# A change to a kernel

A Trainium2 kernel in raw Bass. Each change is traced through the code before it is run; then its result is given, and at the end why.

## The inputs

From the reference program:

~~~python
kernel_name = 'mk_conv_attn_hybrid_d2_conv_nhwc512_r4_12e8d4'
~~~

The reference program's inputs, by name, type and shape:

~~~text
x: float32 [8, 16, 16, 128]
L0_conv_Wf: float32 [128, 16]
L0_conv_bf: float32 [16]
L0_conv_Wg: float32 [128, 16]
L0_conv_bg: float32 [16]
L0_conv_Wh: float32 [128, 16]
L0_conv_bh: float32 [16]
L0_conv_Wv: float32 [16, 128]
L0_conv_bv: float32 [128]
L0_conv_gamma: float32 []
L1_attn_v: float32 [128, 1]
L1_attn_W1: float32 [128, 128]
L1_attn_W2: float32 [128, 128]
L1_attn_W3: float32 [128, 128]
L1_ffn_Wr: float32 [8, 128]
L1_ffn_br: float32 [8]
L1_ffn_W1: float32 [8, 128, 256]
L1_ffn_b1: float32 [8, 256]
L1_ffn_W2: float32 [8, 256, 128]
L1_ffn_b2: float32 [8, 128]
~~~

## The kernel

This version passes the check below.

~~~python
from contextlib import ExitStack
import numpy as np
import concourse.bass as bass
from concourse import mybir
F32 = mybir.dt.float32
BF16 = mybir.dt.bfloat16
F16 = mybir.dt.float16
I32 = mybir.dt.int32
U32 = mybir.dt.uint32
ALU = mybir.AluOpType
ACT = mybir.ActivationFunctionType
AX_X = mybir.AxisListType.X
P = 128
B = 8
S = 256
D = 128
DH = 16
WIN = 5
OLD = WIN - 1
HALF = S // P
TS = 16
TILES = S // TS
E = 8
HID = 256
HH = HID // P
UNITS = E * HH
LEAD = 7
ACC_LAG = 11
W5 = WIN * B
W4 = OLD * B
HCOLS = (S + WIN) * B
STG = (TS + WIN) * B
B2_STEP = 14
EPS = 1e-5
WS = 64.0
NODES = 64
NODE_H = (np.log(22.0) - np.log(1e-8)) / (NODES - 1)
def node_constants():
    a = np.exp(np.log(1e-8) + NODE_H * np.arange(NODES)).astype(np.float32)
    h = np.float32(NODE_H)
    return a, h, float(np.sum(float(h) * np.tanh(a.astype(np.float64))))
def shape_constants():
    a, h, _ = node_constants()
    c = np.zeros((P, 2 * P + 1 + E + W4), np.float32)
    c[:, 0:P] = np.eye(P)
    c[0:NODES, P:2 * P] = h * np.float32(WS)
    c[NODES, P:2 * P] = 1.0
    c[0:NODES, 2 * P] = a / 2
    c[:, 2 * P + 1:2 * P + 1 + E] = np.arange(E)
    for j in range(OLD):
        c[:, 2 * P + 1 + E + j * B:2 * P + 1 + E + (j + 1) * B] = -np.log(OLD - j) * WS
    return c
def build(nc, x, Wf, bf, Wg, bg, Wh, bh, Wv, bv, gamma, v, W1, W2, W3, Wr, br, F1, b1, F2, b2, consts, out):
    K0 = node_constants()[2]
    x_tok_dram = x.rearrange("b h w c -> b (h w) c").rearrange("b (u p) c -> p (b u) c", p=P)
    out_dram = out.rearrange("b h w c -> b (h w) c")
    with ExitStack() as ctx:
        def sb(name, shape, dt=F32):
            return ctx.enter_context(nc.sbuf_tensor(name, shape, dt))
        def pair(name, shape, dt=F32):
            return [sb(f"{name}{i}", shape, dt) for i in range(2)]
        def sem(name):
            return ctx.enter_context(nc.semaphore(name))
        bank = [ctx.enter_context(nc.psum_tensor(f"bank{i}", [P, 512], F32)) for i in range(8)]
        cst = sb("cst", [P, 2 * P + 1 + E + W4])
        ident = cst[:, 0:P]
        fold_w = cst[:, P:2 * P]
        half_nodes = cst[0:NODES, 2 * P:2 * P + 1]
        iota8 = cst[:, 2 * P + 1:2 * P + 1 + E]
        g_init = cst[:, 2 * P + 1 + E:]
        w1 = sb("w1", [P, D])
        w2 = sb("w2", [P, D])
        w3 = sb("w3", [P, D])
        w13 = sb("w13", [P, D])
        vcol = sb("vcol", [P, 1])
        vrep = sb("vrep", [P, P])
        def parts(name, n):
            return [sb(f"{name}_{i}", [P, n], F16) for i in range(2)]
        w2p, w3p, w13p, vp, nvp, wrp = (parts(n, P if n != "wrp" else E) for n in ("w2p", "w3p", "w13p", "vp", "nvp", "wrp"))
        f1p = parts("f1p", E * HID)
        f1s = sb("f1s", [P, E * HID])
        wfg = sb("wfg", [P, 48])
        wh = sb("wh", [P, DH])
        bfg = sb("bfg", [48, 1])
        bhc = sb("bhc", [DH, 1])
        gam = sb("gam", [DH, 1])
        wv = sb("wv", [DH, P])
        bvc = sb("bvc", [P, 1])
        wr_rows = sb("wr_rows", [E, D])
        wrT = sb("wrT", [P, E])
        brb = sb("brb", [P, E])
        f1 = sb("f1", [P, E, HID])
        f2 = sb("f2", [P, UNITS, D])
        b1_rows = sb("b1_rows", [UNITS, P])
        b1T = sb("b1T", [P, UNITS])
        b2s = sb("b2s", [E, D])
        neghalf = sb("neghalf", [P, HALF])
        x_tok = sb("x_tok", [P, B * HALF, D])
        xT = sb("xT", [P, B, S])
        fT = sb("fT", [DH, B, S])
        gT = sb("gT", [DH, B, S])
        hh = sb("hh", [P, B * HALF, DH])
        nmax = pair("nmax", [P, HALF])
        esum = pair("esum", [P, HALF])
        rsum = pair("rsum", [P, HALF])
        prob = pair("prob", [P, HALF, S])
        probT = pair("probT", [P, HALF, S])
        ctxT = pair("ctxT", [DH, S])
        t1T = sb("t1T", [P, S, B])
        bst = pair("bst", [P, HALF, 6])
        bmv = pair("bmv", [P, HALF, 2])
        bve = pair("bve", [P, HALF])
        brs = pair("brs", [P, HALF])
        bnm = pair("bnm", [P, HALF])
        hn = pair("hn", [P, HALF, D])
        hT = sb("hT", [P, S + WIN, B])
        hp = [sb(f"hp{i}", [P, S + WIN, B], F16) for i in range(2)]
        hst = pair("hst", [P, STG])
        hpst = [pair(f"hpst{i}_", [P, STG], F16) for i in range(2)]
        Tf = pair("Tf", [P, W5])
        Tp = [pair(f"Tp{i}_", [P, W5], F16) for i in range(2)]
        th = pair("th", [P, W5, 2])
        GF = pair("GF", [P, W4])
        Z = pair("Z", [NODES, W4])
        DE = pair("DE", [P, W5, 2])
        CC = pair("CC", [P, W5 + B, 2])
        C16 = pair("C16", [P, B, 2], F16)
        R2 = pair("R2", [P, B], F16)
        yh = sb("yh", [P, B])
        ybuf = pair("ybuf", [P, TS, B])
        t2T = sb("t2T", [P, B, TS])
        acc = pair("acc", [P, D])
        mst = sb("mst", [P, 6])
        mmv = sb("mmv", [P, 2])
        mve = sb("mve", [P, 1])
        mrs = sb("mrs", [P, 1])
        xn = sb("xn", [P, D])
        xnT = [pair(f"xnT{i}_", [P, P], F16) for i in range(2)]
        lg = sb("lg", [P, E])
        top = sb("top", [P, 8])
        topi = sb("topi", [P, 8], U32)
        topf = sb("topf", [P, 8])
        mask0 = sb("mask0", [P, E])
        mask = sb("mask", [P, E])
        dl = sb("dl", [P, E])
        ul = sb("ul", [P, E])
        rl = sb("rl", [P, E])
        el = sb("el", [P, E])
        es = sb("es", [P, 1])
        ers = sb("ers", [P, 1])
        rprob = sb("rprob", [P, E])
        r2 = sb("r2", [P, E])
        comb = pair("comb", [P, E])
        combT = sb("combT", [E, P])
        hid = pair("hid", [P, P])
        psA = bank[0:2]
        psS = bank[2:4]
        psH = bank[4]
        psO = bank[5:7]
        psT = bank[7]
        def hidden(k, u):
            return (psA if k >= TILES and u % 2 else [psH] * 2)[0][:, 0:P]
        ld_cst, ld_w, ld_attn, ld_bias, ld_ffn = (sem(n) for n in ("ld_cst", "ld_w", "ld_attn", "ld_bias", "ld_ffn"))
        ld_x = [sem(f"ld_x{g}") for g in range(4)]
        prep = sem("prep")
        pads, init = sem("pads"), sem("init")
        xt_ps, xt_sb, xt_sb_act, fg_ps, f_sb, g_sb, hh_ps, hh_sb = (
            sem(n) for n in ("xt_ps", "xt_sb", "xt_sb_act", "fg_ps", "f_sb", "g_sb", "hh_ps", "hh_sb"))
        wt_ps, wt_sb = sem("wt_ps"), sem("wt_sb")
        sc_ps, mx_done, exp_done, rs_done, pn_done = (sem(n) for n in ("sc_ps", "mx_done", "exp_done", "rs_done", "pn_done"))
        pt_ps, pt_sb, cx_ps, cx_sb, o_ps, t1_done = (sem(n) for n in ("pt_ps", "pt_sb", "cx_ps", "cx_sb", "o_ps", "t1_done"))
        tk_ps, bst_done, bmv_done, bve_done, brs_done, bnm_done = (
            sem(n) for n in ("tk_ps", "bst_done", "bmv_done", "bve_done", "brs_done", "bnm_done"))
        hn_done, ht_ps, ht_done = sem("hn_done"), sem("ht_ps"), sem("ht_done")
        hst_loaded = sem("hst_loaded")
        hpst_loaded = [sem(f"hpst_loaded{i}") for i in range(2)]
        h1_done, h2_done = sem("h1_done"), sem("h2_done")
        split, fsplit = sem("split"), sem("fsplit")
        projected = sem("projected")
        t1_ready = sem("t1_ready")
        tf_ready = sem("tf_ready")
        t2_ready = sem("t2_ready")
        score_ready = sem("score_ready")
        th_ready = sem("th_ready")
        crit_ready = sem("crit_ready")
        z_ready = sem("z_ready")
        r1_ready = sem("r1_ready")
        r2_ready = sem("r2_ready")
        g_ready = sem("g_ready")
        f_ready = sem("f_ready")
        y_ready = sem("y_ready")
        yh_ready = sem("yh_ready")
        c_ready = sem("c_ready")
        d_ready = sem("d_ready")
        e_ready = sem("e_ready")
        t2_done, tok_ps, copied, stats, aggr, ve_done, rstd_done, xn_done, xn_ps, xnT_done, xnT2_done, lg_ps = (
            sem(n) for n in ("t2_done", "tok_ps", "copied", "stats", "aggr", "ve_done", "rstd_done", "xn_done",
                             "xn_ps", "xnT_done", "xnT2_done", "lg_ps"))
        lg_done, top_done, topi_done, topf_done, m0_done, mask_done, dl_done, ul_done, rl_done, r2_done, el_done = (
            sem(n) for n in ("lg_done", "top_done", "topi_done", "topf_done", "m0_done", "mask_done", "dl_done",
                             "ul_done", "rl_done", "r2_done", "el_done"))
        es_done, ers_done, comb_done, ct_ps, ct_done, b2_ps, b2_done = (
            sem(n) for n in ("es_done", "ers_done", "comb_done", "ct_ps", "ct_done", "b2_ps", "b2_done"))
        prob_done = sem("prob_done")
        up_ps, gelu_done = sem("up_ps"), sem("gelu_done")
        down_ps, acc_done = sem("down_ps"), sem("acc_done")
        stored = sem("stored")
        SPLITS = 4 * 2 + 2 + 2
        block = ctx.enter_context(nc.Block())
        def bc(ap, n=WIN):
            return ap.unsqueeze(1).to_broadcast([P, n, B])
        def in5(ap):
            return ap.rearrange("p (w b) -> p w b", b=B)
        def over_tiles(eng, tile):
            for k in range(2):
                tile(k, TS * k, TS, True)
            with eng.Fori(0, (TILES - 2) // 2) as p:
                base = p * (2 * TS)
                tile(2, base + 2 * TS, TS, True)
                tile(3, base + 3 * TS, TS, True)
            tile(TILES, TS * TILES, TS, False)
            tile(TILES + 1, TS * (TILES + 1), ACC_LAG, False)
        def experts_step(k, base, i, last):
            j, jb = k - 1, base - TS
            j2, jb2 = k - 2, base - 2 * TS
            has, has2 = j >= 0 and not last, j2 >= 0
            unit = expert = None
            if i >= LEAD and has:
                unit = (j % 2, jb, i - LEAD)
            if i < LEAD and has2:
                unit = (j2 % 2, jb2, i - LEAD + UNITS)
            if i >= ACC_LAG and (i - ACC_LAG) % 2 == 0 and has:
                expert = (j % 2, jb, (i - ACC_LAG) // 2)
            if i < ACC_LAG and (i - ACC_LAG) % 2 == 0 and has2 and (i + TS - ACC_LAG) // 2 < E:
                expert = (j2 % 2, jb2, (i + TS - ACC_LAG) // 2)
            return ((j % 2, jb) if has else None), unit, expert
        @block.sync
        def _(sp):
            sp.dma_start(cst[:, :], consts).then_inc(ld_cst, 16)
            for g in range(4):
                sp.dma_start(x_tok[:, 4 * g:4 * g + 4, :], x_tok_dram[:, 4 * g:4 * g + 4, :]).then_inc(ld_x[g], 16)
            for dst, src in ((w1[:, :], W1), (w2[:, :], W2), (w3[:, :], W3), (vcol[:, :], v)):
                sp.dma_start(dst, src).then_inc(ld_w, 16)
            sp.dma_start(brb[:, :], br.partition_broadcast(P)).then_inc(ld_ffn, 16)
            sp.dma_start(wr_rows[:, :], Wr).then_inc(ld_ffn, 16)
            sp.dma_start(b1_rows[:, :], b1.rearrange("e (u p) -> (e u) p", p=P)).then_inc(ld_ffn, 16)
            sp.dma_start(b2s[:, :], b2).then_inc(ld_ffn, 16)
            sp.dma_start(f1[:, :, :], F1.rearrange("e d h -> d e h")).then_inc(ld_ffn, 16)
            sp.dma_start(f2[:, :, :], F2.rearrange("e (u p) d -> p (e u) d", p=P)).then_inc(ld_ffn, 16)
            staged = [(hT, hst, hst_loaded)] + [(hp[i], hpst[i], hpst_loaded[i]) for i in range(2)]
            def load(m, base):
                for src, dst, done in staged:
                    flat = src[:, :, :].rearrange("p t b -> p (t b)")
                    sp.dma_start(dst[m % 2][:, :], flat[:, bass.ds(base * B, STG)]).then_inc(done, 16)
            def reload(m, base):
                sp.wait_ge(th_ready, base - TS + 1)
                load(m, base)
            def store(j, base):
                end = base + TS
                sp.wait_ge(acc_done, end)
                sp.wait_ge(b2_done, end)
                sp.dma_start(out_dram[:, bass.ds(base, TS), :], acc[j % 2][:, :]).then_inc(stored, 16)
            sp.wait_ge(ht_done, B)
            sp.wait_ge(pads, 3)
            sp.wait_ge(h2_done, B)
            load(2, 2 * TS)
            for _, _, done in staged:
                sp.wait_ge(done, 16)
            load(3, 3 * TS)
            with sp.Fori(0, (TILES - 4) // 2) as p:
                base = p * (2 * TS)
                for j in range(2):
                    store(j, base + j * TS)
                    reload(j, base + (j + 4) * TS)
            for j in range(TILES - 4, TILES):
                store(j, j * TS)
            sp.wait_ge(stored, (TILES + 1) * TS)
        @block.gpsimd
        def _(pool):
            for t in [hT] + hp:
                pool.memset(t[:, S:S + WIN, :], 0.0).then_inc(pads, 1)
            pool.memset(neghalf[:, :], -0.5).then_inc(pads, 1)
            pool.dma_start(bhc[:, :], bh.rearrange("(p o) -> p o", o=1)).then_inc(ld_bias, 16)
            pool.dma_start(bvc[:, :], bv.rearrange("(p o) -> p o", o=1)).then_inc(ld_bias, 16)
            pool.dma_start(gam[:, :], gamma.partition_broadcast(DH)).then_inc(ld_bias, 16)
            pool.memset(acc[1][:, :], 0.0).then_inc(stored, TS)
            pool.wait_ge(pads, 4)
            for b in range(B):
                pool.wait_ge(bve_done, b + 1)
                pool.tensor_tensor(brs[b % 2][:, :], bve[b % 2][:, :], neghalf[:, :], ALU.pow).then_inc(brs_done, 1)
            pool.tensor_scalar(f1s[:, :], f1[:, :, :].rearrange("p e h -> p (e h)"), WS, None, ALU.mult).then_inc(fsplit, 1)
            pool.wait_ge(fsplit, 1)
            pool.tensor_copy(f1p[0][:, :], f1s[:, :]).then_inc(fsplit, 1)
            pool.wait_ge(fsplit, 2)
            pool.tensor_tensor(f1p[1][:, :], f1s[:, :], f1p[0][:, :], ALU.subtract).then_inc(fsplit, 1)
            def tile(k, base, steps, chain):
                early, _, _ = experts_step(k, base, 0, k > TILES)
                if early:
                    par, jb = early
                    pool.wait_ge(y_ready, jb + TS)
                    t1 = t1T[:, :, :].rearrange("p t b -> p (t b)")[:, bass.ds(jb * B, TS * B)]
                    pool.tensor_tensor(t2T[:, :, :].rearrange("p b t -> p t b"), in5(t1), ybuf[par][:, :, :], ALU.add
                                       ).then_inc(t2_done, TS)
                    pool.wait_ge(ve_done, jb + TS)
                    pool.tensor_tensor(mrs[:, :], mve[:, :], neghalf[:, 0:1], ALU.pow).then_inc(rstd_done, TS)
                    pool.wait_ge(rstd_done, jb + TS)
                    pool.wait_ge(copied, jb + TS)
                    pool.tensor_scalar(xn[:, :], acc[par][:, :], mmv[:, 0:1], mrs[:, 0:1], ALU.subtract, ALU.mult
                                       ).then_inc(xn_done, TS)
                    pool.wait_ge(ers_done, jb + TS)
                    pool.tensor_scalar(rprob[:, :], el[:, :], ers[:, 0:1], None, ALU.mult).then_inc(prob_done, TS)
                    pool.wait_ge(mask_done, jb + TS)
                    pool.wait_ge(prob_done, jb + TS)
                    pool.tensor_tensor(comb[par][:, :], rprob[:, :], mask[:, :], ALU.mult).then_inc(comb_done, TS)
            over_tiles(pool, tile)
        @block.scalar
        def _(act):
            act.dma_start(wfg[:, 0:DH], Wf).then_inc(ld_attn, 16)
            act.dma_start(wfg[:, 32:32 + DH], Wg).then_inc(ld_attn, 16)
            act.dma_start(bfg[0:DH, :], bf.rearrange("(p o) -> p o", o=1)).then_inc(ld_attn, 16)
            act.dma_start(bfg[32:32 + DH, :], bg.rearrange("(p o) -> p o", o=1)).then_inc(ld_attn, 16)
            act.dma_start(wh[:, :], Wh).then_inc(ld_attn, 16)
            act.dma_start(wv[:, :], Wv).then_inc(ld_attn, 16)
            for g in (1, 3):
                act.wait_ge(xt_ps, g + 1)
                act.copy(xT[:, 2 * g:2 * g + 2, :].rearrange("p b s -> p (b s)"), bank[g][:, :]).then_inc(xt_sb_act, 1)
            def copy_g(c):
                act.wait_ge(ld_attn, 16 * 6)
                act.wait_ge(fg_ps, c + 1)
                act.activation(gT[:, 2 * c:2 * c + 2, :].rearrange("p b s -> p (b s)"), bank[6 + c % 2][32:32 + DH, :],
                               ACT.Identity, bias=bfg[32:32 + DH, 0:1]).then_inc(g_sb, 1)
            def copy_hh():
                act.wait_ge(hh_ps, 1)
                act.copy(hh[:, :, :].rearrange("p i d -> p (i d)"), bank[4][:, 0:B * HALF * DH]).then_inc(hh_sb, 1)
            def exp_rows(b):
                act.wait_ge(mx_done, b + 1)
                if b >= 2:
                    act.wait_ge(pt_ps, b - 1)
                for u in range(HALF):
                    act.activation(prob[b % 2][:, u, :], bank[b % 2][:, u * S:(u + 1) * S], ACT.Exp,
                                   bias=nmax[b % 2][:, u:u + 1], accum_out=esum[b % 2][:, u:u + 1]).then_inc(exp_done, 1)
            def copy_probT(b):
                act.wait_ge(pt_ps, b + 1)
                if b >= 2:
                    act.wait_ge(cx_ps, b - 1)
                act.copy(probT[b % 2][:, :, :].rearrange("p j n -> p (j n)"), bank[2 + b % 2][:, :]).then_inc(pt_sb, 1)
            def normalise(b):
                act.wait_ge(bnm_done, b + 1)
                act.wait_ge(brs_done, b + 1)
                if b >= 2:
                    act.wait_ge(ht_ps, b - 1)
                for u in range(HALF):
                    act.activation(hn[b % 2][:, u, :], bank[6][:, u * P:(u + 1) * P], ACT.Identity,
                                   bias=bnm[b % 2][:, u:u + 1], scale=brs[b % 2][:, u:u + 1]).then_inc(hn_done, 1)
            def copy_hT(b):
                act.wait_ge(ht_ps, b + 1)
                act.copy(hp[0][:, 0:S, b], bank[7][:, 0:S]).then_inc(h1_done, 1)
                act.copy(hT[:, 0:S, b], bank[7][:, 0:S]).then_inc(ht_done, 1)
            copy_g(0)
            for i in range(B + 4):
                if i < 3:
                    copy_g(i + 1)
                if i < B:
                    exp_rows(i)
                if i == B:
                    act.wait_ge(prep, 2)
                    act.activation(ul[:, :], vrep[:, 0:E], ACT.Gelu)
                if i == 1:
                    copy_hh()
                if 0 <= i - 1 < B:
                    copy_probT(i - 1)
                if 0 <= i - 4 < B:
                    copy_hT(i - 4)
                if 0 <= i - 3 < B:
                    normalise(i - 3)
            def tanh_of_item(p):
                act.activation(Tp[0][p][:, :], psA[p][:, 0:W5], ACT.Tanh, scale=1 / WS).then_inc(t1_ready, 1)
                act.activation(Tf[p][:, :], psA[p][:, 0:W5], ACT.Tanh, scale=1 / WS).then_inc(tf_ready, 1)
            act.wait_ge(projected, 1)
            tanh_of_item(1)
            act.wait_ge(z_ready, 1)
            act.activation(GF[1][0:NODES, :], Z[1][:, :], ACT.Tanh, bias=half_nodes, scale=half_nodes).then_inc(f_ready, 1)
            def tile(k, base, steps, chain):
                for i in range(steps):
                    first = k == 0 and i == 0
                    n = base + i
                    p = (i - 1) % 2
                    early, unit, _ = experts_step(k, base, i, k > TILES)
                    if chain and not first:
                        act.wait_ge(projected, n + 1)
                        tanh_of_item(p)
                    if early:
                        par, jb = early
                        if i == 4:
                            act.wait_ge(xn_ps, jb + TS)
                            act.copy(xnT[0][par][:, :], psT[:, 0:P]).then_inc(xnT_done, TS)
                        if i == 8:
                            act.wait_ge(dl_done, jb + TS)
                            act.activation(ul[:, :], dl[:, :], ACT.Tanh, scale=0.5).then_inc(ul_done, TS)
                    if chain and not first:
                        act.wait_ge(score_ready, n)
                        act.activation(th[p][:, 0:W4, 1], psS[p][:, 0:W4], ACT.Tanh, bias=-K0 / 2, scale=0.5 / WS
                                       ).then_inc(th_ready, 1)
                    if early and i == 1:
                        act.wait_ge(stats, jb + TS)
                        if k >= 2:
                            act.wait_ge(stored, jb)
                        act.copy(acc[par][:, :], psT[:, 0:P]).then_inc(copied, TS)
                    if early and i == 8:
                        act.wait_ge(ul_done, jb + TS)
                        act.activation(rl[:, :], ul[:, :], ACT.Identity, bias=1.0, scale=-1.0).then_inc(rl_done, TS)
                    if chain and not first:
                        act.wait_ge(z_ready, n + 1)
                        act.activation(GF[p][0:NODES, :], Z[p][:, :], ACT.Tanh, bias=half_nodes, scale=half_nodes).then_inc(f_ready, 1)
                    if unit:
                        jp, jb, u = unit
                        act.wait_ge(up_ps, jb + u + 1)
                        act.activation(hid[u % 2][:, :], hidden(k, u), ACT.Gelu, bias=b1T[:, u:u + 1], scale=1 / WS
                                       ).then_inc(gelu_done, 1)
            over_tiles(act, tile)
        @block.tensor
        def _(pe):
            pe.wait_ge(ld_cst, 16)
            for g in range(4):
                pe.wait_ge(ld_x[g], 16)
                for c in range(4):
                    mm = pe.transpose(bank[g][:, c * P:(c + 1) * P], x_tok[:, 4 * g + c, :], ident)
                mm.then_inc(xt_ps, 1)
            def project_fg(c):
                pe.wait_ge((xt_sb, xt_sb_act)[c % 2], c // 2 + 1)
                if c == 0:
                    pe.wait_ge(ld_attn, 16 * 6)
                    pe.wait_ge(prep, 1)
                if c >= 2:
                    pe.wait_ge(f_sb, c - 1)
                    pe.wait_ge(g_sb, c - 1)
                pe.matmul(bank[6 + c % 2][0:48, :], wfg[:, :], xT[:, 2 * c:2 * c + 2, :].rearrange("p b s -> p (b s)"),
                          start=True, stop=True).then_inc(fg_ps, 1)
            def project_h():
                pe.wait_ge(xt_sb, 2)
                pe.wait_ge(xt_sb_act, 2)
                for t in range(B * HALF):
                    mm = pe.matmul(bank[4][:, t * DH:(t + 1) * DH],
                                   xT[:, t // HALF, (t % HALF) * P:(t % HALF + 1) * P], wh[:, :], start=True, stop=True)
                mm.then_inc(hh_ps, 1)
                pe.wait_ge(ld_ffn, 16 * 6)
                pe.transpose(bank[5][:, 0:E], wr_rows[:, :], ident[0:E, 0:E])
                pe.transpose(bank[5][:, 64:64 + UNITS], b1_rows[:, :], ident[0:UNITS, 0:UNITS]).then_inc(wt_ps, 1)
            def scores(b):
                pe.wait_ge(f_sb, b // 2 + 1)
                pe.wait_ge(g_sb, b // 2 + 1)
                if b < 2:
                    pe.wait_ge((xt_sb, xt_sb_act)[b], 1)
                if b >= 2:
                    pe.wait_ge(exp_done, 2 * (b - 1))
                for u in range(HALF):
                    mm = pe.matmul(bank[b % 2][:, u * S:(u + 1) * S], fT[:, b, u * P:(u + 1) * P], gT[:, b, :],
                                   start=True, stop=True)
                mm.then_inc(sc_ps, 1)
            def transpose_prob(b):
                pe.wait_ge(pn_done, b + 1)
                if b >= 2:
                    pe.wait_ge(pt_sb, b - 1)
                for j in range(HALF):
                    for u in range(HALF):
                        mm = pe.transpose(bank[2 + b % 2][:, j * S + u * P:j * S + (u + 1) * P],
                                          prob[b % 2][:, u, j * P:(j + 1) * P], ident)
                mm.then_inc(pt_ps, 1)
            def context(b):
                pe.wait_ge(pt_sb, b + 1)
                pe.wait_ge(hh_sb, 1)
                if b >= 1:
                    pe.wait_ge(cx_sb, b)
                for j in range(HALF):
                    mm = pe.matmul(bank[4][0:DH, 0:S], hh[:, HALF * b + j, :], probT[b % 2][:, j, :],
                                   start=(j == 0), stop=(j == HALF - 1))
                mm.then_inc(cx_ps, 1)
            def project_out(b):
                pe.wait_ge(cx_sb, b + 1)
                pe.wait_ge(wt_sb, 1)
                if b >= 1:
                    pe.wait_ge(t1_done, b)
                pe.matmul(bank[5][:, 0:S], wv[:, :], ctxT[b % 2][:, :], start=True, stop=True).then_inc(o_ps, 1)
            def transpose_t1(b):
                pe.wait_ge(t1_done, b + 1)
                if b >= 1:
                    pe.wait_ge(hn_done, 2 * b)
                    pe.wait_ge(bst_done, 2 * b)
                for u in range(HALF):
                    mm = pe.transpose(bank[6][:, u * P:(u + 1) * P], t1T[:, u * P:(u + 1) * P, b], ident)
                mm.then_inc(tk_ps, 1)
            def transpose_h(b):
                pe.wait_ge(hn_done, 2 * (b + 1))
                if b >= 1:
                    pe.wait_ge(ht_done, b)
                    pe.wait_ge(h2_done, b)
                for u in range(HALF):
                    mm = pe.transpose(bank[7][:, u * P:(u + 1) * P], hn[b % 2][:, u, :], ident)
                mm.then_inc(ht_ps, 1)
            project_fg(0)
            for i in range(B + 4):
                if i < 3:
                    project_fg(i + 1)
                if i < B:
                    scores(i)
                if 0 <= i - 3 < B:
                    transpose_t1(i - 3)
                if 0 <= i - 2 < B:
                    context(i - 2)
                if 0 <= i - 4 < B:
                    transpose_h(i - 4)
                if i == 0:
                    project_h()
                if 0 <= i - 1 < B:
                    transpose_prob(i - 1)
                if 0 <= i - 2 < B:
                    project_out(i - 2)
            pe.wait_ge(pads, 3)
            pe.wait_ge(h1_done, B)
            pe.wait_ge(h2_done, B)
            pe.wait_ge(exp_done, 2 * B)
            pe.wait_ge(split, SPLITS)
            PRODUCTS = [(0, 0), (1, 0), (0, 1)]
            ALL_PRODUCTS = PRODUCTS + [(1, 1)]
            def product(out, weight, data, start, stop, which=PRODUCTS):
                for n, (i, j) in enumerate(which):
                    mm = pe.matmul(out, weight[i], data[j], start=(start and n == 0),
                                   stop=(stop and n == len(which) - 1))
                return mm
            w2w, w3w, w13w, vw, nvw = ([t[:, :] for t in w] for w in (w2p, w3p, w13p, vp, nvp))
            def h_parts(k, i, steps):
                if k < 2:
                    return [hp[j][:, k * TS + i:k * TS + i + steps, :].rearrange("p t b -> p (t b)") for j in range(2)]
                return [hpst[j][k % 2][:, i * B:(i + steps) * B] for j in range(2)]
            product(psA[1][:, 0:W5], w2w, h_parts(0, 0, WIN), True, True).then_inc(projected, 1)
            def early_work(i, par, jb):
                if i == 0:
                    pe.wait_ge(t2_done, jb + TS)
                    pe.transpose(psT[:, 0:P], t2T[:, :, :].rearrange("p b t -> p (b t)"), ident).then_inc(tok_ps, TS)
                if i == 3:
                    pe.wait_ge(xn_done, jb + TS)
                    pe.transpose(psT[:, 0:P], xn[:, :], ident).then_inc(xn_ps, TS)
                if i == 5:
                    pe.wait_ge(xnT_done, jb + TS)
                    pe.wait_ge(xnT2_done, jb + TS)
                    for n, (i3, j2) in enumerate(PRODUCTS):
                        mm = pe.matmul(psT[:, 0:E], xnT[j2][par][:, :], wrp[i3][:, :], start=(n == 0),
                                       stop=(n == len(PRODUCTS) - 1))
                    mm.then_inc(lg_ps, TS)
                if i == 11:
                    pe.wait_ge(comb_done, jb + TS)
                    pe.transpose(psT[0:E, 0:P], comb[par][:, :], ident).then_inc(ct_ps, TS)
                if i == 13:
                    pe.wait_ge(ct_done, jb + TS)
                    pe.matmul(psT[:, 0:P], combT[:, :], b2s[:, :], start=True, stop=True).then_inc(b2_ps, TS)
            def tile(k, base, steps, chain):
                for i in range(steps):
                    first = k == 0 and i == 0
                    n = base + i
                    p = (i - 1) % 2
                    early, unit, _ = experts_step(k, base, i, k > TILES)
                    q = i % 2
                    if chain and not first:
                        relu = [bc(C16[p][:, :, 1]), bc(R2[p][:, :])]
                        pe.wait_ge(r1_ready, n)
                        product(in5(psA[p][:, 0:W5]), w3w, relu, False, False, ALL_PRODUCTS[:2])
                        pe.wait_ge(r2_ready, n)
                        product(in5(psA[p][:, 0:W5]), w3w, relu, False, True, ALL_PRODUCTS[2:]).then_inc(projected, 1)
                        pe.wait_ge(g_ready, n)
                        product(psS[p][:, 0:W4], nvw, [Tp[j][1 - p][:, B:W5] for j in range(2)], True, False)
                        pe.wait_ge(f_ready, n)
                        pe.matmul(psS[p][:, 0:W4], fold_w, GF[1 - p][:, :], start=False, stop=False)
                        tanh4 = [Tp[j][p][:, 0:W4] for j in range(2)]
                        pe.wait_ge(t1_ready, n + 1)
                        product(psS[p][:, 0:W4], vw, tanh4, False, False, PRODUCTS[:2])
                    if chain:
                        if i == 0 and k > 1:
                            for done in hpst_loaded:
                                pe.wait_ge(done, base - TS)
                        if first:
                            pe.wait_ge(tf_ready, 1)
                        product(psA[q][:, 0:W5], w2w, h_parts(k, i + 1, WIN), True, False)
                        product(in5(psA[q][:, 0:W5]), w13w, [bc(h) for h in h_parts(k, i, 1)],
                                False, False)
                        pe.wait_ge(t2_ready, n + 1)
                    if chain and not first:
                        product(psS[p][:, 0:W4], vw, tanh4, False, True, PRODUCTS[2:]).then_inc(score_ready, 1)
                    _, before, _ = (experts_step(k, base, i - 1, k > TILES) if i else
                                    experts_step(k - 1, base - TS, TS - 1, k - 1 > TILES))
                    if before and not (k >= TILES and unit):
                        pe.wait_ge(gelu_done, before[1] + before[2] + 1)
                    elif before:
                        pe.wait_ge(gelu_done, before[1] + before[2] + (1 if k == TILES and i == 0 else 0))
                    if unit:
                        jp, jb, u = unit
                        if not before:
                            if k == 1 and u == 0:
                                pe.wait_ge(fsplit, 3)
                            else:
                                pe.wait_ge(gelu_done, jb + u)
                        product(hidden(k, u), [f1p[m][:, u * P:(u + 1) * P] for m in range(2)],
                                [xnT[m][jp][:, :] for m in range(2)], True, True).then_inc(up_ps, 1)
                    if before:
                        jp, jb, u = before
                        e, half = u // HH, u % HH
                        pe.wait_ge(gelu_done, jb + u + 1)
                        if half == 0 and not (k == 1 and e < 2):
                            pe.wait_ge(acc_done, jb + 2 * (e - 2) + 2)
                        mm = pe.matmul(psO[e % 2][:, 0:D], hid[u % 2][:, :], f2[:, u, :],
                                       start=(half == 0), stop=(half == HH - 1))
                        if half == HH - 1:
                            mm.then_inc(down_ps, 2)
                    if early:
                        early_work(i, *early)
            over_tiles(pe, tile)
        @block.vector
        def _(dve):
            def split2(whole, to, done):
                dve.tensor_scalar(to[0][:, :], whole, WS, None, ALU.mult).then_inc(split, 1)
                dve.wait_ge(split, done + 1)
                dve.scalar_tensor_tensor(to[1][:, :], whole, WS, to[0][:, :], ALU.mult, ALU.subtract).then_inc(split, 1)
                return done + 2
            dve.memset(wfg[:, DH:32], 0.0).then_inc(prep, 1)
            for g in (0, 2):
                dve.wait_ge(xt_ps, g + 1)
                dve.tensor_copy(xT[:, 2 * g:2 * g + 2, :].rearrange("p b s -> p (b s)"), bank[g][:, :]).then_inc(xt_sb, 1)
            dve.wait_ge(ld_w, 16 * 4)
            dve.tensor_copy(vrep[:, :], vcol[:, 0:1].to_broadcast([P, P])).then_inc(prep, 1)
            dve.tensor_tensor(w13[:, :], w1[:, :], w3[:, :], ALU.add).then_inc(prep, 1)
            def copy_f(c):
                dve.wait_ge(ld_attn, 16 * 6)
                dve.wait_ge(fg_ps, c + 1)
                dve.tensor_scalar(fT[:, 2 * c:2 * c + 2, :].rearrange("p b s -> p (b s)"), bank[6 + c % 2][0:DH, :],
                                  bfg[0:DH, 0:1], None, ALU.add).then_inc(f_sb, 1)
            copy_f(0)
            def split_weights():
                dve.wait_ge(prep, 3)
                done = 0
                for whole, to in ((w2, w2p), (w3, w3p), (w13, w13p), (vrep, vp)):
                    done = split2(whole[:, :], to, done)
                dve.wait_ge(split, done)
                for i in range(2):
                    dve.tensor_scalar(nvp[i][:, :], vp[i][:, :], -1.0, None, ALU.mult).then_inc(split, 1)
                return done + 2
            def row_max(b):
                dve.wait_ge(sc_ps, b + 1)
                if b >= 2:
                    dve.wait_ge(exp_done, 2 * (b - 1))
                dve.tensor_reduce(nmax[b % 2][:, :], bank[b % 2][:, :].rearrange("p (u m) -> p u m", u=HALF),
                                  AX_X, ALU.max, negate=True).then_inc(mx_done, 1)
            def normalise_prob(b):
                dve.wait_ge(exp_done, 2 * (b + 1))
                dve.reciprocal(rsum[b % 2][:, :], esum[b % 2][:, :]).then_inc(rs_done, 1)
                dve.wait_ge(rs_done, b + 1)
                for u in range(HALF):
                    ins = dve.tensor_scalar(prob[b % 2][:, u, :], prob[b % 2][:, u, :], rsum[b % 2][:, u:u + 1], None,
                                            ALU.mult)
                ins.then_inc(pn_done, 1)
            def context(b):
                dve.wait_ge(ld_bias, 16 * 3)
                dve.wait_ge(cx_ps, b + 1)
                if b >= 2:
                    dve.wait_ge(o_ps, b - 1)
                dve.tensor_scalar(ctxT[b % 2][:, :], bank[4][0:DH, 0:S], bhc[:, 0:1], gam[:, 0:1], ALU.add, ALU.mult
                                  ).then_inc(cx_sb, 1)
            def residual(b):
                dve.wait_ge(o_ps, b + 1)
                dve.scalar_tensor_tensor(t1T[:, :, b], bank[5][:, 0:S], bvc[:, 0:1], xT[:, b, :], ALU.add, ALU.add
                                         ).then_inc(t1_done, 1)
            def moments(b):
                dve.wait_ge(tk_ps, b + 1)
                for u in range(HALF):
                    dve.bn_stats(bst[b % 2][:, u, :], bank[6][:, u * P:(u + 1) * P]).then_inc(bst_done, 1)
                dve.wait_ge(bst_done, 2 * (b + 1))
                if b >= 2:
                    dve.wait_ge(bnm_done, b - 1)
                for u in range(HALF):
                    ins = dve.bn_aggr(bmv[b % 2][:, u, :], bst[b % 2][:, u, :])
                ins.then_inc(bmv_done, 1)
                dve.wait_ge(bmv_done, b + 1)
                if b >= 2:
                    dve.wait_ge(brs_done, b - 1)
                dve.tensor_scalar(bve[b % 2][:, :], bmv[b % 2][:, :, 1], EPS, None, ALU.add).then_inc(bve_done, 1)
            def shift(b):
                dve.wait_ge(brs_done, b + 1)
                if b >= 2:
                    dve.wait_ge(hn_done, 2 * (b - 1))
                dve.scalar_tensor_tensor(bnm[b % 2][:, :], bmv[b % 2][:, :, 0], -1.0, brs[b % 2][:, :], ALU.mult,
                                         ALU.mult).then_inc(bnm_done, 1)
            def second_part_h(b):
                dve.wait_ge(ht_ps, b + 1)
                dve.wait_ge(h1_done, b + 1)
                dve.wait_ge(ht_done, b + 1)
                dve.tensor_tensor(hp[1][:, 0:S, b], bank[7][:, 0:S], hp[0][:, 0:S, b], ALU.subtract).then_inc(h2_done, 1)
            def initial_state():
                for q in range(2):
                    dve.memset(th[q][:, :, 0], 0.0).then_inc(init, 1)
                    dve.memset(th[q][:, W4:W5, 1], 1.0).then_inc(init, 1)
                    dve.memset(CC[q][:, :, :], 0.0).then_inc(init, 1)
                    dve.memset(GF[q][NODES:P, :], 0.0).then_inc(init, 1)
                    dve.memset(Z[q][:, :], 1.0).then_inc(z_ready if q == 1 else init, 1)
                dve.memset(C16[0][:, :, :], 0.0).then_inc(r1_ready, 1)
                dve.memset(R2[0][:, :], 0.0).then_inc(r2_ready, 1)
            for i in range(B + 4):
                if i < 3:
                    copy_f(i + 1)
                if i < B:
                    row_max(i)
                if 0 <= i - 3 < B:
                    moments(i - 3)
                if 0 <= i - 2 < B:
                    context(i - 2)
                if i < B:
                    normalise_prob(i)
                if 0 <= i - 3 < B:
                    shift(i - 3)
                if 0 <= i - 2 < B:
                    residual(i - 2)
                if 0 <= i - 4 < B:
                    second_part_h(i - 4)
                if i == 0:
                    done = split_weights()
                if i == 1:
                    dve.wait_ge(wt_ps, 1)
                    dve.tensor_copy(wrT[:, :], bank[5][:, 0:E]).then_inc(prep, 1)
                    dve.tensor_copy(b1T[:, :], bank[5][:, 64:64 + UNITS]).then_inc(wt_sb, 1)
                    dve.wait_ge(prep, 4)
                    split2(wrT[:, :], wrp, done)
                if i == B + 1:
                    initial_state()
            dve.wait_ge(init, 9)
            dve.tensor_copy(GF[1][NODES:P, :], g_init[NODES:P, :]).then_inc(g_ready, 1)
            dve.wait_ge(tf_ready, 1)
            dve.wait_ge(t1_ready, 1)
            dve.tensor_tensor(Tp[1][1][:, :], Tf[1][:, :], Tp[0][1][:, :], ALU.subtract).then_inc(t2_ready, 1)
            dve.wait_ge(ht_done, B)
            dve.tensor_copy(ybuf[0][:, 0, :], hT[:, 0, :]).then_inc(y_ready, 1)
            for side, ready in ((0, d_ready), (1, e_ready)):
                dve.tensor_scalar(DE[0][:, :, side].rearrange("p (w b) -> p w b", b=B), bc(hT[:, 0, :]), 0.5, None,
                                  ALU.mult).then_inc(ready, 1)
            def early_work(i, par, jb, other):
                n = jb + TS
                if i == 1:
                    dve.wait_ge(tok_ps, n)
                    dve.bn_stats(mst[:, :], psT[:, 0:P]).then_inc(stats, TS)
                if i == 2:
                    dve.wait_ge(stats, n)
                    dve.bn_aggr(mmv[:, :], mst[:, :]).then_inc(aggr, TS)
                    dve.wait_ge(aggr, n)
                    dve.tensor_scalar(mve[:, :], mmv[:, 1:2], EPS, None, ALU.add).then_inc(ve_done, TS)
                if i == 5:
                    dve.wait_ge(xnT_done, n)
                    dve.tensor_tensor(xnT[1][par][:, :], psT[:, 0:P], xnT[0][par][:, :], ALU.subtract
                                      ).then_inc(xnT2_done, TS)
                if i == 6:
                    dve.wait_ge(lg_ps, n)
                    dve.scalar_tensor_tensor(lg[:, :], psT[:, 0:E], 1 / WS, brb[:, :], ALU.mult, ALU.add
                                             ).then_inc(lg_done, TS)
                    dve.wait_ge(lg_done, n)
                    dve.max(top[:, :], lg[:, :]).then_inc(top_done, TS)
                if i == 7:
                    dve.wait_ge(top_done, n)
                    dve.max_index(topi[:, :], top[:, :], lg[:, :]).then_inc(topi_done, TS)
                    dve.tensor_scalar(dl[:, :], lg[:, :], top[:, 0:1], None, ALU.subtract).then_inc(dl_done, TS)
                if i == 8:
                    dve.wait_ge(topi_done, n)
                    dve.tensor_copy(topf[:, :], topi[:, :]).then_inc(topf_done, TS)
                    dve.wait_ge(topf_done, n)
                    dve.tensor_scalar(mask0[:, :], iota8, topf[:, 0:1], None, ALU.is_equal).then_inc(m0_done, TS)
                if i == 9:
                    dve.wait_ge(rl_done, n)
                    dve.reciprocal(r2[:, :], rl[:, :]).then_inc(r2_done, TS)
                    other()
                    dve.wait_ge(r2_done, n)
                    dve.scalar_tensor_tensor(el[:, :], ul[:, :], 1.0, r2[:, :], ALU.add, ALU.mult).then_inc(el_done, TS)
                    dve.wait_ge(m0_done, n)
                    dve.scalar_tensor_tensor(mask[:, :], iota8, topf[:, 1:2], mask0[:, :], ALU.is_equal, ALU.add
                                             ).then_inc(mask_done, TS)
                if i == 10:
                    dve.wait_ge(el_done, n)
                    dve.reduce_sum(es[:, :], el[:, :], AX_X).then_inc(es_done, TS)
                    dve.wait_ge(es_done, n)
                    dve.reciprocal(ers[:, :], es[:, :]).then_inc(ers_done, TS)
                if i == 12:
                    dve.wait_ge(ct_ps, n)
                    dve.tensor_copy(combT[:, :], psT[0:E, 0:P]).then_inc(ct_done, TS)
                if i == B2_STEP:
                    dve.wait_ge(b2_ps, n)
                    dve.wait_ge(acc_done, jb + 2 * ((i - ACC_LAG + 1) // 2))
                    dve.tensor_tensor(acc[par][:, :], acc[par][:, :], psT[:, 0:P], ALU.add).then_inc(b2_done, TS)
            def mix(p, a, b, out=None):
                flat = [t[:, a:b, :].rearrange("p c two -> p (c two)") for t in (out or CC[p], th[p], DE[p])]
                return dve.tensor_tensor_scan(flat[0], flat[1], flat[2], 0.0, ALU.mult, ALU.add)
            def halves(to, frm, side, by):
                return dve.scalar_tensor_tensor(DE[to][:, :, side].rearrange("p (w b) -> p w b", b=B),
                                                CC[frm][:, B:W5 + B, 1].rearrange("p (w b) -> p w b", b=B), by,
                                                bc(yh[:, :]), ALU.mult, ALU.add)
            def add_expert(par, jb, e):
                dve.wait_ge(down_ps, jb + 2 * (e + 1))
                if e == 0:
                    dve.wait_ge(comb_done, jb + TS)
                    dve.wait_ge(copied, jb + TS)
                else:
                    dve.wait_ge(acc_done, jb + 2 * e)
                if e == (B2_STEP + 1 - ACC_LAG) // 2:
                    dve.wait_ge(b2_done, jb + TS)
                dve.scalar_tensor_tensor(acc[par][:, :], psO[e % 2][:, 0:D], comb[par][:, e:e + 1], acc[par][:, :],
                                         ALU.mult, ALU.add).then_inc(acc_done, 2)
            def tile(k, base, steps, chain):
                for i in range(steps):
                    n = base + i
                    p, q = (i - 1) % 2, i % 2
                    early, _, expert = experts_step(k, base, i, k > TILES)
                    if chain and not (k == 0 and i == 0):
                        dve.wait_ge(tf_ready, n + 1)
                        dve.tensor_tensor(Tp[1][p][:, :], Tf[p][:, :], Tp[0][p][:, :], ALU.subtract
                                          ).then_inc(t2_ready, 1)
                        if not (k == 0 and i == 1):
                            halves(p, q, 1, 0.5).then_inc(e_ready, 1)
                    def other():
                        if expert:
                            add_expert(*expert)
                    if early:
                        early_work(i, *early, other)
                    if not (early and i == 9):
                        other()
                    if chain and not (k == 0 and i == 0):
                        dve.wait_ge(th_ready, n)
                        dve.wait_ge(d_ready, n)
                        dve.wait_ge(e_ready, n)
                        mix(p, 0, B, C16[q]).then_inc(r1_ready, 1)
                        mix(p, 0, B).then_inc(crit_ready, 1)
                        dve.scalar_tensor_tensor(Z[p][:, 0:W4 - B], th[p][0:NODES, B:W4, 1], -1.0,
                                                 th[p][0:NODES, B:W4, 1], ALU.mult, ALU.max).then_inc(z_ready, 1)
                        attended = CC[p][:, 0:B, 1]
                        dve.wait_ge(crit_ready, n)
                        dve.wait_ge(r1_ready, n + 1)
                        dve.scalar_tensor_tensor(R2[q][:, :], attended, 0.0, C16[q][:, :, 1], ALU.max, ALU.subtract
                                                 ).then_inc(r2_ready, 1)
                        if i == 0 and k > 1:
                            dve.wait_ge(hst_loaded, base - TS)
                        h = hT[:, k * TS + i, :] if k < 2 else hst[k % 2][:, i * B:(i + 1) * B]
                        y = ybuf[k % 2][:, i, :]
                        dve.scalar_tensor_tensor(y, attended, 0.0, h, ALU.max, ALU.add
                                                 ).then_inc(y_ready, 1)
                        dve.tensor_scalar(GF[p][NODES:P, 0:W4 - B], psS[p][NODES:P, B:W4], -K0 * WS, 0.0, ALU.add, ALU.min
                                          ).then_inc(g_ready, 1)
                        mix(p, B, W5).then_inc(c_ready, 1)
                        dve.wait_ge(y_ready, n + 1)
                        dve.tensor_scalar(yh[:, :], y, 0.5, None, ALU.mult).then_inc(yh_ready, 1)
                        dve.wait_ge(c_ready, n)
                        dve.wait_ge(yh_ready, n)
                        halves(q, p, 0, -0.5).then_inc(d_ready, 1)
            over_tiles(dve, tile)
_INS = ["x", "L0_conv_Wf", "L0_conv_bf", "L0_conv_Wg", "L0_conv_bg", "L0_conv_Wh", "L0_conv_bh", "L0_conv_Wv",
        "L0_conv_bv", "L0_conv_gamma", "L1_attn_v", "L1_attn_W1", "L1_attn_W2", "L1_attn_W3", "L1_ffn_Wr",
        "L1_ffn_br", "L1_ffn_W1", "L1_ffn_b1", "L1_ffn_W2", "L1_ffn_b2"]
def kernel(**inputs):
    import numpy as _np
    import concourse.bacc as _bacc
    from concourse import mybir as _mybir
    from concourse.bass_utils import run_bass_kernel_spmd as _run
    nc = _bacc.Bacc("TRN2", target_bir_lowering=False, num_devices=1)
    arrays, args = {}, []
    for name in _INS:
        a = _np.ascontiguousarray(inputs[name])
        arrays[f"in_{name}_dram"] = a
        args.append(nc.dram_tensor(f"in_{name}_dram", a.shape, _mybir.dt.from_np(a.dtype), kind="ExternalInput").ap())
    c = shape_constants()
    arrays["shape_constants_dram"] = c
    args.append(nc.dram_tensor("shape_constants_dram", c.shape, F32, kind="ExternalInput").ap())
    args.append(nc.dram_tensor("out_0_dram", (8, 16, 16, 128), F32, kind="ExternalOutput").ap())
    build(nc, *args)
    r = _run(nc, [arrays], core_ids=[0])
    return r.results[0]["out_0_dram"]
~~~

## The check

Each version is built for the chip and then run in the instruction-level simulator with its race detector on. The run must end, and the outputs must be finite and agree with the reference within bounds. A version can fail by a data race, a semaphore race, a deadlock, NaN or inf, wrong values, a read of memory that it has not written, or a refusal by the build. The simulator fills memory that was never written with NaN and refuses most reads of bytes that still belong to an earlier tile.

## Change 1, to the kernel above

~~~diff
--- before.py
+++ after.py
@@ -409,14 +409,14 @@
                     if early and i == 8:
                         act.wait_ge(ul_done, jb + TS)
                         act.activation(rl[:, :], ul[:, :], ACT.Identity, bias=1.0, scale=-1.0).then_inc(rl_done, TS)
-                    if chain and not first:
-                        act.wait_ge(z_ready, n + 1)
-                        act.activation(GF[p][0:NODES, :], Z[p][:, :], ACT.Tanh, bias=half_nodes, scale=half_nodes).then_inc(f_ready, 1)
                     if unit:
                         jp, jb, u = unit
                         act.wait_ge(up_ps, jb + u + 1)
                         act.activation(hid[u % 2][:, :], hidden(k, u), ACT.Gelu, bias=b1T[:, u:u + 1], scale=1 / WS
                                        ).then_inc(gelu_done, 1)
+                    if chain and not first:
+                        act.wait_ge(z_ready, n + 1)
+                        act.activation(GF[p][0:NODES, :], Z[p][:, :], ACT.Tanh, bias=half_nodes, scale=half_nodes).then_inc(f_ready, 1)
             over_tiles(act, tile)
         @block.tensor
         def _(pe):
@@ -566,13 +566,9 @@
                         product(in5(psA[p][:, 0:W5]), w3w, relu, False, False, ALL_PRODUCTS[:2])
                         pe.wait_ge(r2_ready, n)
                         product(in5(psA[p][:, 0:W5]), w3w, relu, False, True, ALL_PRODUCTS[2:]).then_inc(projected, 1)
-                        pe.wait_ge(g_ready, n)
+                        if k == 0 and i == 1:
+                            pe.wait_ge(t2_ready, 1)
                         product(psS[p][:, 0:W4], nvw, [Tp[j][1 - p][:, B:W5] for j in range(2)], True, False)
-                        pe.wait_ge(f_ready, n)
-                        pe.matmul(psS[p][:, 0:W4], fold_w, GF[1 - p][:, :], start=False, stop=False)
-                        tanh4 = [Tp[j][p][:, 0:W4] for j in range(2)]
-                        pe.wait_ge(t1_ready, n + 1)
-                        product(psS[p][:, 0:W4], vw, tanh4, False, False, PRODUCTS[:2])
                     if chain:
                         if i == 0 and k > 1:
                             for done in hpst_loaded:
@@ -582,8 +578,14 @@
                         product(psA[q][:, 0:W5], w2w, h_parts(k, i + 1, WIN), True, False)
                         product(in5(psA[q][:, 0:W5]), w13w, [bc(h) for h in h_parts(k, i, 1)],
                                 False, False)
+                    if chain and not first:
+                        pe.wait_ge(g_ready, n)
+                        pe.wait_ge(f_ready, n)
+                        pe.matmul(psS[p][:, 0:W4], fold_w, GF[1 - p][:, :], start=False, stop=False)
+                        tanh4 = [Tp[j][p][:, 0:W4] for j in range(2)]
+                        pe.wait_ge(t1_ready, n + 1)
+                        product(psS[p][:, 0:W4], vw, tanh4, False, False, PRODUCTS[:2])
                         pe.wait_ge(t2_ready, n + 1)
-                    if chain and not first:
                         product(psS[p][:, 0:W4], vw, tanh4, False, True, PRODUCTS[2:]).then_inc(score_ready, 1)
                     _, before, _ = (experts_step(k, base, i - 1, k > TILES) if i else
                                     experts_step(k - 1, base - TS, TS - 1, k - 1 > TILES))
@@ -599,7 +601,7 @@
                             else:
                                 pe.wait_ge(gelu_done, jb + u)
                         product(hidden(k, u), [f1p[m][:, u * P:(u + 1) * P] for m in range(2)],
-                                [xnT[m][jp][:, :] for m in range(2)], True, True).then_inc(up_ps, 1)
+                                [xnT[m][jp][:, :] for m in range(2)], True, True, ALL_PRODUCTS).then_inc(up_ps, 1)
                     if before:
                         jp, jb, u = before
                         e, half = u // HH, u % HH
~~~

### Trace

1. Hunks in order.
 - ACT: the Tanh writing `GF[p][0:NODES]` (`z_ready`, `f_ready`) moves behind the Gelu (`up_ps`, `gelu_done`, `hid`, psH).
 - PE: `nvw` into psS[p] loses its `g_ready` wait and gains `t2_ready >= 1` at n=1; fold and the first vw products leave this place.
 - PE: the g, f, t1 waits, fold and vw products reappear after the psA[q] products; the `t2_ready` wait moves under `not first`.
 - PE: the up product uses `ALL_PRODUCTS`, adding `f1p[1]` times `xnT[1]`.

2. Does the Gelu ahead of the Tanh close a cycle? ACT step n waits for step n's up product. PE reaches that after `f_ready` n. The Tanh before the loop gives 1 and step n gives n+1, so n comes from ACT step n-1. PE also waits `gelu_done` from the previous step's unit. At k=1, i=7, u=0 it waits `fsplit` 3, from Pool work that needs no GF. At a middle trip, k=2, i=0, u is 9 with `before` u=8, finished by ACT a step earlier. No edge leads from PE's step-n unit to ACT's step-n Tanh, so no cycle forms.

3. Can DVE or early work close it instead? DVE step n needs `th_ready` n, which ACT raises before its Gelu. At i=5 DVE wants `xnT_done` from ACT i=4; at i=9, `rl_done` from i=8. `add_expert` for e runs at i=2e+11, while its down matmul runs at i=2e+9. Apart from `th_ready` n, each of these producers is at an earlier step.

4. Can the later Tanh still be reading Z[p] when DVE rewrites it at n+2? DVE waits `th_ready` n+2, hence `score_ready` n+2, hence PE's `f_ready` n+2, which follows the Tanh of step n. Likewise `GF[p]` is rewritten by ACT and DVE at n+2 only after `score_ready` n+2, later than PE's fold at n+1 that read it.

5. Does `nvw` with start=True strike psS[p] too early? psS[0] and psS[1] are banks 2 and 3. For n=3, p=0, the old contents were read at n=1: by ACT's Tanh, and by DVE's GF clamp, which raises `g_ready` to 2. PE step 2 waited `g_ready` 2. `r1_ready` 3 comes from DVE step 2 after `th_ready` 2, covering ACT's read at step 1. The removed `g_ready` 3 concerned DVE step 2 reading bank 3, a different bank. The same spacing holds at n=255.

6. And the first use of banks 2 and 3? Their last prologue readers are the probT copies; PE's `context` waited `pt_sb` b+1 up to 8. That closes n=1 and n=2.

7. Are the operands of `nvw` ready? At n=1, p=0, it reads Tp[*][1]; `t2_ready` 1 is DVE's subtract, itself after `t1_ready` and `tf_ready`. At n=2 it reads Tp[*][0], covered by `t2_ready` 2 waited in step 1. ACT rewrites Tp[1-p] at n+1 after `projected` n+2, issued behind `nvw`; the Trainium skill's TensorE page says matmuls start and complete in program order.

8. Does dropping the n=0 `t2_ready` wait expose psA? n=0 writes psA[0]. n=1 writes psA[1], read by the initial Tanhs; `tf_ready` 1 was waited at `first`, and `t2_ready` 1 stands before it at n=1. From n=2, psA[q] was read by ACT at n-1, closed by `t2_ready` n in PE step n-1. After n=255, hidden on psA[0] at k=16 follows `t2_ready` 256.

9. Does psS[p], open while psA[q] starts, lose its partial sum? The Trainium skill's PSUM page says a first-matmul flag clears only its own bank. psA is banks 0 and 1, psS banks 2 and 3. Fold then adds, and the last vw product stops the group.

10. Do the hpst reloads overtake reads? A tile m reload waits `th_ready` 16m-15; PE's last read of tile m-2 is at n=16m-17, earlier still. The `hpst_loaded` wait stays before the products.

11. The fourth up product: `f1p[1]` is complete at `fsplit` 3, `xnT[1]` at `xnT2_done`, waited by PE at i=5 before the first unit at i=7. Flags become start at 0, stop at 3. The term is the product of two fp16 remainders at the same factor 64, so it brings the value nearer the float product. Both operands were already read in other products.

12. Every semaphore keeps one incrementing engine and monotone thresholds; `tanh4` is set and used in one branch. The riskiest access is `nvw` into psS[p] without `g_ready` n; `pe.wait_ge(g_ready, n)` of the preceding step, with `r1_ready` n, closes it. The forecast is a pass.

Verdict before the run: it passes the check (chance of passing: 92 in 100).

### Result

The version passed the check.

## Why change 1 passed

A near version failed with a data race:

~~~text
RaceCondition: Single-core race (core 0)
WRITE(Tp1_1) without proper synchronization with prior op READ(Tp1_1) which is PE instruction #158, but this WRITE is only synchronized with PE instructions through #145.
Prior Instruction I-1449 :  PE Matmult out=[dt.float32@bank2_set:[[512, 128], [1, 32]]] in=[dt.float16@Tp1_1_set+8:[[40, 128], [1, 32]], dt.float16@nvp_0_set:[[128, 128], [1, 128]]] start_tensor_calc=False stop_tensor_calc=False tile_size=(128, 128) tile_position=(0, 0) 
[cut]
~~~

From that version to this one:

~~~diff
--- before.py
+++ after.py
@@ -567,4 +567,6 @@
                         pe.wait_ge(r2_ready, n)
                         product(in5(psA[p][:, 0:W5]), w3w, relu, False, True, ALL_PRODUCTS[2:]).then_inc(projected, 1)
+                        if k == 0 and i == 1:
+                            pe.wait_ge(t2_ready, 1)
                         product(psS[p][:, 0:W4], nvw, [Tp[j][1 - p][:, B:W5] for j in range(2)], True, False)
                     if chain:
~~~

The change could most easily have broken at the first `nvw` product, n=1. It reads `Tp[j][1 - p][:, B:W5]` with p=0, so `Tp[1][1]`, which DVE fills before its loop with the subtract `.then_inc(t2_ready, 1)`.

In the earlier kernel PE executed `pe.wait_ge(t2_ready, n + 1)` under `if chain:` at n=0 too, so `t2_ready` 1 came before step 1. The change moves that wait under `not first`, so n=0 loses it, and at n=1 the moved wait stands behind `nvw`. The old `g_ready` 1 would not have helped: DVE raises it before the subtract.

The added `if k == 0 and i == 1: pe.wait_ge(t2_ready, 1)` closes the gap. The near version differs only by lacking it. Its message names a read of `Tp1_1` at +8 with `nvp_0` into bank2, which is `psS[0]`. That is the n=1 `nvw`. The unordered write is likely the first subtract, since the message does not name its instruction. The n=2 write is ordered behind `projected` 3, which PE issues after that `nvw`.

From n=2 on, step n-1's `pe.wait_ge(t2_ready, n + 1)` already gives `t2_ready` n. The rule, that a read and a write of the same bytes need an order between them, comes from the message, which saw the read run first; the missing order follows from the code.

On a chip. No chip run of this version is shown, and a pass in the simulator leaves that open.

The trace in hindsight. Step 7 decided it: it tied the n=1 read of `Tp[*][1]` to DVE's first subtract and `t2_ready` 1. Step 8 noticed the dropped n=0 wait and tested only psA, where its counts hold.

Step 12 is false in "Every semaphore keeps one incrementing engine": `stored` is raised by Pool's memset of `acc[1]` (by `TS`) and by sync's output DMAs (16 each); the change leaves both alone. Step 12 also ranks the missing `g_ready` wait as the riskiest access, while the near run raced on `Tp1_1`.

The pass settles, for the simulator, the doubts over the Gelu order, psS reuse and the fourth up product.

To carry over. When a wait is moved under a condition that skips the first trip, check whether that trip's wait also ordered a prologue write, and whether the next trip's earlier reads still have a wait in front of them.
